# A change to a kernel

A Trainium2 kernel in raw Bass. Each change is traced through the code before it is run; then its result is given, and at the end why.

## The inputs

From the reference program:

~~~python
kernel_name = 'mk_lm_tower_d1_tok_ids256_r4_b7be50'
~~~

The reference program's inputs, by name, type and shape:

~~~text
x: int32 [2, 2048]
L0_tok_ple_table: float32 [32000, 512]
L0_attn_ln_g: float32 [64]
L0_attn_ln_b: float32 [64]
L0_attn_in_w: float32 [256, 64]
L0_attn_conv_w: float32 [128, 4]
L0_attn_conv_b: float32 [128]
L0_attn_out_w: float32 [64, 256]
L0_attn_f_in_w: float32 [256, 128]
L0_attn_f_conv_w: float32 [128, 4]
L0_attn_f_conv_b: float32 [128]
L0_attn_f_xproj_w: float32 [40, 128]
L0_attn_f_dt_w: float32 [128, 8]
L0_attn_f_dt_b: float32 [128]
L0_attn_f_Alog: float32 [128, 16]
L0_attn_f_D: float32 [128]
L0_attn_f_out_w: float32 [128, 128]
L0_attn_b_in_w: float32 [256, 128]
L0_attn_b_conv_w: float32 [128, 4]
L0_attn_b_conv_b: float32 [128]
L0_attn_b_xproj_w: float32 [40, 128]
L0_attn_b_dt_w: float32 [128, 8]
L0_attn_b_dt_b: float32 [128]
L0_attn_b_Alog: float32 [128, 16]
L0_attn_b_D: float32 [128]
L0_attn_b_out_w: float32 [128, 128]
L0_ffn_router_w: float32 [32, 64]
L0_ffn_router_b: float32 [32]
L0_ffn_W1: float32 [32, 64, 16]
L0_ffn_b1: float32 [32, 16]
L0_ffn_W2: float32 [32, 16, 64]
L0_ffn_b2: float32 [32, 64]
~~~

## The kernel

This version passes the check below. Parts that the changes do not touch are left out, as marked.

~~~python
from contextlib import ExitStack
import numpy as np
import concourse.bass as bass
from concourse import mybir
from concourse.alu_op_type import AluOpType as ALU
ACT = mybir.ActivationFunctionType
F32 = mybir.dt.float32
BF16 = mybir.dt.bfloat16
I32 = mybir.dt.int32
AX = mybir.AxisListType.X
P = 128
T = 512
NQ = 4
NR = 4
BIG = float(2.0 ** 120)
EPS = 1e-5
REV = slice(None, None, -1)
class Chain:
    def __init__(self, eng, sem):
        self.eng, self.sem, self.base, self.k = eng, sem, 0, 0
    def mark(self, ins):
        ins.then_inc(self.sem, 1)
        self.k += 1
    def wait(self):
        self.eng.wait_ge(self.sem, self.base + self.k)
    def step(self, ins):
        self.mark(ins)
        self.wait()
    def loop(self, start, end, body, per):
        base, k0 = self.base, self.k
        with self.eng.Fori(start, end) as i:
            self.base, self.k = base + k0 + (i - start) * per, 0
            body(i)
            assert self.k == per, self.k
        self.base, self.k = base, k0 + (end - start) * per
def build(nc, ins, out):
    x, table = ins["x"], ins["L0_tok_ple_table"]
    B, L = x.shape
    V, HID = table.shape
    DM = ins["L0_attn_ln_g"].shape[0]
    DH = ins["L0_attn_conv_w"].shape[0]
    NS = ins["L0_attn_f_Alog"].shape[1]
    R = ins["L0_attn_f_dt_w"].shape[1]
    E, _, H = ins["L0_ffn_W1"].shape
    SLICE = 3
    NTOK = B * L
    TILES = NTOK // P
    TB = TILES // B
    TC = T // P
    NCH = NTOK // T
    CB = L // T
    NBLK = E * H // P
    UNITS = 2 * NCH
    ARENA = 88 * 256
    DIRS = ("f", "b")
    assert DH == P and NQ * 32 == DH and NR * 4 == NS and 2 * DM == P
    with ExitStack() as ctx:
        def sb(name, shape, dt=F32):
            return ctx.enter_context(nc.sbuf_tensor(name, shape, dt))
        sems = {}
        def sem(name):
            if name not in sems:
                sems[name] = ctx.enter_context(nc.semaphore(name))
            return sems[name]
        ps = ctx.enter_context(nc.psum_tensor("ps", [P, 8, T], F32))
        bc_dram = nc.dram_tensor("bc_dram", (2, 2 * NS, NTOK), F32, kind="Internal").ap()
# ... lines 67 to 69 left out
        wT = sb("wT", [P, 16, P])
        gate_wT = sb("gate_wT", [DM, P])
        router_wT = sb("router_wT", [DM + 1, E])
# ... lines 73 to 81 left out
        w1 = sb("w1", [DM, E, H])
        b1 = sb("b1", [P, NBLK])
        w2 = sb("w2", [P, NBLK, DM])
        b2 = sb("b2", [E, DM])
        pick = sb("pick", [E + 1, NBLK, P], BF16)
        rank = sb("rank", [P, E])
# ... lines 88 to 90 left out
        gate = sb("gate", [P, NTOK])
        PADW = L + 3
        xs = sb("xs", [P, 2, B, PADW])
# ... lines 94 to 97 left out
        ohTb = sb("ohTb", [E + 1, T], BF16)
        arena = sb("arena", [P, ARENA])
        def carve(of, at, *shape, rows=P):
            n = int(np.prod(shape))
            v = of[0:rows, at:at + n]
            if len(shape) > 1:
                names = "abcd"[:len(shape)]
                v = v.rearrange(f"p ({' '.join(names)}) -> p {' '.join(names)}",
                                **{k: s for k, s in zip(names, shape)})
            return v, at + n
# ... lines 108 to 137 left out
        hc, a = carve(arena, a, 2, NR, T)
        rep, a = carve(arena, a, B, 2, NR, T)
        assert a <= ARENA
        EXTRA = 2 * T + 4 * TC * DM
        extra = sb("extra", [P, EXTRA])
        bc_sb, _ = carve(extra, 0, 2, T, rows=2 * NS)
        ga, a = carve(extra, 0, 2, T)
        h1, a = carve(extra, a, TC, DM)
        sq3, a = carve(extra, a, TC, DM)
        lg, a = carve(extra, a, TC, E)
        oh, a = carve(extra, a, TC, E)
        mx, a = carve(extra, a, TC)
        mx2, a = carve(extra, a, TC)
        assert a <= EXTRA
        xs0 = xs[:, 0].rearrange("p d w -> p (d w)")
        hid, a = carve(xs0, 0, NBLK, T)
        xfT, a = carve(xs0, a, T, rows=DM + 1)
        ohT, a = carve(xs0, a, T, rows=E)
        h1b, a = carve(xs0, a, TC, DM)
        xc3, a = carve(xs0, a, TC, DM)
        xf, a = carve(xs0, a, TC, DM)
        fin, a = carve(xs0, a, TC, DM)
        assert a <= 2 * PADW
        def conv_wT(d, k):
            return wT[:, 2 + 4 * d + k, :]
        def flat(ap):
            return ap.rearrange("p a b -> p (a b)")
        A = lambda n: ins["L0_attn_" + n]
        loads = []
        def load(dst, src):
            loads.append((dst, src))
# ... lines 169 to 187 left out
        F = lambda n: ins["L0_ffn_" + n]
# ... lines 189 to 195 left out
        NLN = 2 * B
        UPD = NCH
        PAIR = 2 * NQ * NR
        def bank(b, tile):
            return 3 + (NQ * NR * b + tile) % 3
        def bank_age(b, tile):
            at = NQ * NR * b + tile
            return next(n for n in range(1, PAIR) if (at - n) % PAIR % 3 == at % 3)
        SIDE, SIDE2 = 2, 7
        def xs_at(d, i, b, shift=0):
            return xs[:, d, b, bass.ds((i - CB * d) * T + shift, T)]
        def z_at(d, i, b):
            return z[:, d, bass.ds((i - CB * d) * T + b * L, T)]
        def follows(d, i, b):
            if b == 0:
                return d, i, 1
            return (1 if isinstance(i, int) and i == CB - 1 else d), i + 1, 0
        def is_unit(i, b, *units):
            return isinstance(i, int) and 2 * i + b in units
        def a2_items(i, b):
            u = 2 * i + b
            if isinstance(i, int) and i == CB - 1:
                return [(u + UPD, 1, i + CB, b)]
            return [(u * 2 + 2, 0, i + 1, b), (u * 2 + 3, 1, i + CB, b)]
        def a2_before(i, b):
            if is_unit(i, b, 0):
                return None
            pi, pb = (i, 0) if b else (i - 1, 1)
            m = (pi * 2 + pb) + UPD if isinstance(pi, int) and pi == CB - 1 else (pi * 2 + pb) * 2 + 3
            return m, 1, pi + CB, pb
        def c_chunk(i, b, lag):
            bb = (b + lag) % 2
            j = i - CB - (lag - b + 1) // 2
            m = j * 2 + bb
            return None if isinstance(m, int) and not 0 <= m < NCH else (m, j, bb)
        def tokens(j, bb):
            return j * -1 + (CB * bb + CB - 1)
        def wait(eng, name, value):
            if not (isinstance(value, int) and value <= 0):
                eng.wait_ge(sem(name), value)
# ... lines 236 to 246 left out
            def body(i):
                unit(1, i, 1)
                unit(1, i + 1, 0)
# ... lines 250 to 261 left out
            def store_bc(item, d, i, b):
                k = b if isinstance(i, int) and i == 0 else d
                to = bc_dram[d, :, bass.ds(i * T + (b * L - CB * d * T), T)]
                sp.wait_ge(sem("bc_in_sbuf"), item + 1)
                sp.dma_start(to, bc_sb[:, k, :]) \
                  .then_inc(sem(f"bc_in_dram_{k}"), 16)
# ... lines 268 to 280 left out
            def store(m, j, bb):
                to = out.rearrange("b (t p) d -> p (b t) d", p=P)[:, bass.ds(tokens(j, bb) * TC, TC), :]
                sp.wait_ge(sem("fin_ready"), m + 2)
                sp.dma_start(to, fin) \
                  .then_inc(sem("out_done"), 16)
# ... lines 286 to 289 left out
            def unit(d, i, b):
                if not is_unit(i, b, 0, UNITS - 1):
                    load_rep(*follows(d, i, b))
                if d == 0 or is_unit(i, b, UPD):
                    if a2_before(i, b):
                        store_bc(*a2_before(i, b))
                if d == 0 and not (isinstance(i, int) and i == CB - 1):
                    store_bc(*a2_items(i, b)[0])
                if d and c_chunk(i, b, 3):
                    store(*c_chunk(i, b, 3))
# ... lines 300 to 302 left out
            sp.wait_ge(sem("out_done"), 16 * (NCH + 1))
# ... lines 304 to 306 left out
            def fill_where(view, pattern, base, fill):
                ch.step(pool.affine_select(out=view, in_=view, compare_op=ALU.not_equal, fill=fill,
                                           base=base, pattern=pattern, channel_multiplier=1))
# ... lines 310 to 329 left out
            def softplus(unit, b):
                pool.wait_ge(sem("sp_c"), unit + 1)
                pool.tensor_tensor(l_, l_, e_, ALU.subtract).then_inc(sem("sp_log1p"), 1)
                pool.wait_ge(sem("sp_log1p"), unit + 1)
                pool.tensor_tensor(dt[:, b], v_, l_, ALU.add).then_inc(sem("dt_ready"), 1)
            def by_c(i, b, q):
                done = (2 * i + b) * NQ + q
                if q == 0:
                    pool.wait_ge(sem(f"rep_in_{b}"), i * 64 + 64)
                if not (is_unit(i, b, 0) and q < 2):
                    pool.wait_ge(sem("summed"), done - 1)
                pool.wait_ge(sem("scans"), done * NR + NR)
                pool.tensor_tensor(flat(hc[:, q % 2]), flat(hs[:, q % 2]), flat(rep[:, b, 1]), ALU.mult) \
                    .then_inc(sem("hc_ready"), 1)
            def unit(d, i, b):
                for q in range(NQ):
                    by_c(i, b, q)
                    if q == 0 and not is_unit(i, b, UNITS - 1):
                        softplus(2 * i + b + 1, 1 - b)
# ... lines 349 to 351 left out
        def _(pe):
# ... lines 353 to 357 left out
            def turn(slot, src, at=0):
                k, m = src.shape[0], src.shape[1]
                return pe.transpose(ps[0:m, slot // 4, (slot % 4) * P + at:(slot % 4) * P + at + k],
                                    src, ident[0:k, 0:k])
# ... lines 362 to 383 left out
                def turn_chunk(c):
                    n = CB * b + c
                    if n >= 2:
                        pe.wait_ge(sem("uT_act"), n - 1)
                        pe.wait_ge(sem("uT_dve"), n - 1)
                    for t in range(TC):
                        tr = pe.transpose(ps[:, c % 2, t * P:t * P + P], flat(u2d[:, TB * b + TC * c + t]), ident[:])
                    tr.then_inc(sem("turned"), 1)
# ... lines 392 to 408 left out
            def a2_conv(m, d, i, b):
                wait(pe, "bc_in_sbuf", m)
                for k in range(4):
                    mm = pe.matmul(ps[:, SIDE, :], conv_wT(d, k), xs_at(d, i, b, k),
                                   start=(k == 0), stop=(k == 3))
                mm.then_inc(sem("xs_ps"), 1)
            def a2_z(m, d, i, b, free):
                wait(pe, *free)
                pe.matmul(ps[:, SIDE2, :], wT[:, 10 + d, :], xs_at(d, i, b, 3),
                          start=True, stop=True).then_inc(sem("z_ps"), 1)
            def a2_bc(m, d, i, b):
                pe.wait_ge(sem("xs_ready"), m + 1)
                pe.matmul(ps[:, SIDE, :], wT[:, 15, :],
                          xs_at(d, i, b), start=True, stop=True).then_inc(sem("bc_ps"), 1)
            for b in range(B):
                stage_a1(b)
            pe.wait_ge(sem("act_ready"), NCH)
            pe.wait_ge(sem("act_r_ready"), NCH)
            pe.wait_ge(sem("gate_ready"), NCH)
            for b in range(B):
                a2_conv(b, 0, 0, b)
                a2_z(b, 0, 0, b, ("z_ready", b))
                a2_bc(b, 0, 0, b)
            def pre(d, i, b, free):
                wait(pe, *free)
                pe.matmul(ps[:, SIDE2, :], dtproj[:, d, :], xs_at(d, i, b), start=True, stop=True) \
                  .then_inc(sem("pre_ps"), 1)
            def spread_group(i, b, q):
                done = (2 * i + b) * NQ + q
                if q == 0:
                    pe.wait_ge(sem("du_ready"), 2 * i + b + 1)
                wait(pe, "dbu_ready", done)
                pe.matmul(ps[:, 1, :], spread[:, q, :], du[:, b], start=True, stop=True) \
                  .then_inc(sem("du_spread"), 1)
                if q == 0:
                    pe.wait_ge(sem("dt_ready"), 2 * i + b + 1)
                wait(pe, "decay_ready", done * NR)
                pe.matmul(ps[:, 0, :], spread[:, q, :], dt[:, b], start=True, stop=True) \
                  .then_inc(sem("dt_spread"), 1)
            def nsum(d, i, b, q):
                if q == 0:
                    wait(pe, "yz_ready", 2 * i + b)
                    pe.matmul(ps[:, 6, :], skip[:, d, :], xs_at(d, i, b),
                              start=True, stop=False, skip_group_check=True)
                pe.wait_ge(sem("hc_ready"), (2 * i + b) * NQ + q + 1)
                for r in range(NR):
                    mm = pe.matmul(ps[32 * q:32 * q + 32, 6, :], fold[:], hc[:, q % 2, r],
                                   start=False, stop=(r == NR - 1), skip_group_check=True)
                mm.then_inc(sem("summed"), 1)
            def c_front(s, m, j, bb):
                if s == 3:
                    wait(pe, "softplus_a", m + UPD + 3 if not isinstance(m, int) else min(m + UPD + 3, UNITS))
                    wait(pe, "logits_read", m)
                    pe.matmul(ps[:, SIDE2, :], wT[:, 12, :], z[:, 0, bass.ds(tokens(j, bb) * T, T)],
                              start=True, stop=True).then_inc(sem("dir_out"), 1)
                if s == 4:
                    pe.wait_ge(sem("gated"), m * 2 + 1)
                    pe.wait_ge(sem("yz_ready"), m + UPD + 1)
                    pe.matmul(ps[:, SIDE2, :], wT[:, 13, :], z[:, 1, bass.ds(j * T + bb * L, T)],
                              start=True, stop=True).then_inc(sem("dir_out"), 1)
                if s == 5:
                    pe.wait_ge(sem("gated"), m * 2 + 2)
                    for t in range(TC):
                        for d in range(2):
                            mm = pe.matmul(ps[:, SIDE2, t * DM:t * DM + DM], ga[:, d, t * P:t * P + P],
                                           wT[:, 14, DM * d:DM * d + DM], start=(d == 0), stop=(d == 1))
                    mm.then_inc(sem("attn_ps"), 1)
            def c_middle(s, m, j, bb):
                if s == 1:
                    if isinstance(m, int) and m >= NCH - 3:
                        pe.wait_ge(sem("h1_sum"), m + 1)
                    else:
                        pe.wait_ge(sem("softplus_a"), m + UPD + 4)
                    pe.wait_ge(sem("xf_ready"), m + 1)
                    for h in range(TC // 2):
                        tr = pe.transpose(ps[:, SIDE2, h * P:h * P + P], flat(xf[:, 2 * h:2 * h + 2]), ident[:])
                    tr.then_inc(sem("xfT_ps"), 1)
                if s == 2:
                    pe.wait_ge(sem("xfT_ready"), m * 2 + 2)
                    for t in range(TC):
                        mm = pe.matmul(ps[:, SIDE2, t * E:t * E + E], xfT[:, t * P:t * P + P], router_wT[:],
                                       start=True, stop=True)
                    mm.then_inc(sem("logits_ps"), 1)
                if s == 3:
                    pe.wait_ge(sem("choice_ready"), m + 1)
                    pe.wait_ge(sem("fin_ready"), m + 1)
                    for t in range(TC):
                        tr = pe.transpose(ps[0:E, SIDE, t * P:t * P + P], oh[:, t], ident[:])
                    tr.then_inc(sem("choice_ps"), 1)
                if s >= 4:
                    k = s - 4
                    if k == 0:
                        pe.wait_ge(sem("choiceT_bf16"), m + 1)
                    else:
                        pe.wait_ge(sem("hidden"), m * NBLK + k)
                    pe.matmul(ps[:, SIDE, :], pick[:, k, :], ohTb[:], start=True, stop=False)
                    pe.matmul(ps[:, SIDE, :], w1[:, 8 * k:8 * k + 8, :].rearrange("p e h -> p (e h)"),
                              xfT[0:DM, :], start=False, stop=True).then_inc(sem("hidden_ps"), 1)
            def c_end(s, m, j, bb):
                if s < 2:
                    if s == 0:
                        pe.wait_ge(sem("hidden"), m * NBLK + NBLK)
                    for t in range(2 * s, 2 * s + 2):
                        for k in range(NBLK):
                            pe.matmul(ps[:, SIDE, t * DM:t * DM + DM], hid[:, k, t * P:t * P + P], w2[:, k, :],
                                      start=(k == 0), stop=False)
                        mm = pe.matmul(ps[:, SIDE, t * DM:t * DM + DM], ohT[:, t * P:t * P + P], b2[:],
                                       start=False, stop=True)
                    if s == 1:
                        mm.then_inc(sem("moe_ps"), 1)
            def c_slot(i, b, s):
                for lag, step in ((3, c_end), (2, c_middle), (1, c_front)):
                    if c_chunk(i, b, lag):
                        step(s, *c_chunk(i, b, lag))
            def unit(d, i, b):
                nd, ni, nb = follows(d, i, b)
                for s in range(2 * NQ):
                    q = s // 2
                    if s % 2 == 0:
                        spread_group(i, b, q)
                    elif q >= 2:
                        nsum(d, i, b, q - 2)
                    elif b:
                        nsum(d, i, 0, q + 2)
                    elif not is_unit(i, b, 0):
                        nsum(0 if is_unit(i, b, UPD) else d, i - 1, 1, q + 2)
                    if s == 0 and not is_unit(i, b, UNITS - 1):
                        if d == 0:
                            items = a2_items(i, b)
                            pre(nd, ni, nb, ("z_ready", items[0][0]))
                        elif is_unit(i, b, UPD, UPD + 1):
                            pre(nd, ni, nb, ("z_ready", 2 * UPD))
                        else:
                            pre(nd, ni, nb, ("h1_sum", (i - CB) * 2 + b - 1))
                    if d == 0 or is_unit(i, b, UPD):
                        if s == 0 and a2_before(i, b):
                            a2_bc(*a2_before(i, b))
                    if d == 0:
                        items = a2_items(i, b)
                        read = ("softplus_a", 2 * i + b + 2)
                        if len(items) == 2:
                            if s == 1:
                                a2_conv(*items[0])
                                a2_z(*items[0], read)
                            if s == 4:
                                a2_bc(*items[0])
                        if s == 5:
                            a2_conv(*items[-1])
                            a2_z(*items[-1], ("z_ready", items[-1][0]) if len(items) == 2 else read)
                    else:
                        c_slot(i, b, s)
            pe.wait_ge(sem("z_ready"), B)
            pre(0, 0, 0, ("z_ready", B))
            units(pe, unit)
# ... lines 563 to 568 left out
        def _(act_e):
            def ln_squares(ordinal, xc, sq):
                act_e.wait_ge(sem("ln_centred"), ordinal)
                act_e.activation(sq, xc, ACT.Square).then_inc(sem("ln_squares"), 1)
            def ln_rsqrt(ordinal, width):
                act_e.wait_ge(sem("ln_sumsq"), ordinal)
                act_e.activation(lns[:, 2, 0:width], lns[:, 1, 0:width], ACT.Ln, scale=1.0 / DM,
                                 bias=eps[:, 0:1]).then_inc(sem("ln_log"), 1)
                act_e.wait_ge(sem("ln_log"), ordinal)
                act_e.activation(lns[:, 3, 0:width], lns[:, 2, 0:width], ACT.Exp, scale=-0.5) \
                     .then_inc(sem("ln_rsqrt"), 1)
            def exp_ln_tables():
                act_e.preload_act_table_set("natural_log_exp_and_others")
# ... lines 582 to 606 left out
            def a2_silus(m, d, i, b):
                act_e.wait_ge(sem("xs_ps"), m + 1)
                act_e.wait_ge(sem("z_ps"), m + 1)
                act_e.activation(xs_at(d, i, b), ps[:, SIDE, :], ACT.Silu,
                                 bias=conv_b[:, 1 + d:2 + d]).then_inc(sem("xs_ready"), 1)
                act_e.activation(z_at(d, i, b), ps[:, SIDE2, :], ACT.Silu) \
                     .then_inc(sem("z_ready"), 1)
            def layernorm(ordinal):
                ln_squares(ordinal, flat(xc), flat(sq))
                ln_rsqrt(ordinal, TB)
# ... lines 617 to 625 left out
            def softplus(d, i, b, first=False):
# ... lines 627 to 631 left out
                act_e.activation(w_, ps[:, SIDE2, :], ACT.Abs, bias=dt_b[:, d:d + 1]).then_inc(sem("softplus_a"), 1)
                act_e.wait_ge(sem("softplus_a"), unit + 1)
                act_e.activation(e_, w_, ACT.Exp, scale=-1.0).then_inc(sem("softplus_e"), 1)
                act_e.wait_ge(sem("softplus_e"), unit + 1)
                act_e.activation(w_, e_, ACT.Identity, bias=1.0).then_inc(sem("softplus_w"), 1)
                act_e.wait_ge(sem("softplus_w"), unit + 1)
                act_e.activation(l_, w_, ACT.Ln).then_inc(sem("softplus_l"), 1)
            def decays(d, i, b, q, half):
                done = (2 * i + b) * NQ + q
                if half == 0:
                    act_e.wait_ge(sem("dt_spread"), done + 1)
                for r in range(2 * half, 2 * half + 2):
                    tile = NR * q + r
                    if not (is_unit(i, b, 0) and tile < 3):
                        act_e.wait_ge(sem("scans"), done * NR + r + 1 - bank_age(b, tile))
                    act_e.activation(ps[:, bank(b, tile), :], ps[:, 0, :], ACT.Exp,
                                     scale=negA[:, d, q, r:r + 1]).then_inc(sem("decay_ready"), 1)
            def c_front(s, m, j, bb):
                if s == 5:
                    ln_squares(m + (NLN + 1), flat(xc3), flat(sq3))
                if s == 6:
                    ln_rsqrt(m + (NLN + 1), TC)
            def c_middle(s, m, j, bb):
                if s == 1:
                    act_e.wait_ge(sem("xfT_ps"), m + 1)
                    for h in range(2):
                        act_e.activation(
                            xfT[0:DM, :].rearrange("p (g h t) -> p g h t", h=2, t=P)[:, :, h],
                            ps[DM * h:DM * h + DM, SIDE2, 0:T // 2].rearrange("p (g t) -> p g t", t=P),
                            ACT.Copy).then_inc(sem("xfT_ready"), 1)
                if s == 3:
                    act_e.wait_ge(sem("choiceT"), m + 1)
                    act_e.activation(ohTb[0:E, :], ohT, ACT.Copy).then_inc(sem("choiceT_bf16"), 1)
                if s >= 4:
                    k = s - 4
                    act_e.wait_ge(sem("hidden_ps"), m * NBLK + k + 1)
                    act_e.activation(hid[:, k, :], ps[:, SIDE, :], ACT.Relu, bias=b1[:, k:k + 1]) \
                         .then_inc(sem("hidden"), 1)
            def c_slot(i, b, s):
                for lag, step in ((2, c_middle), (1, c_front)):
                    if c_chunk(i, b, lag):
                        step(s, *c_chunk(i, b, lag))
            def unit(d, i, b):
                for s in range(2 * NQ):
                    decays(d, i, b, s // 2, s % 2)
                    if s == 1 and not is_unit(i, b, UNITS - 1):
                        softplus(*follows(d, i, b))
                    if d == 0:
                        items = a2_items(i, b)
                        if s == 3 and len(items) == 2:
                            a2_silus(*items[0])
                            exp_ln_tables()
                        if s == 7:
                            a2_silus(*items[-1])
                            exp_ln_tables()
                    else:
                        c_slot(i, b, s)
# ... lines 689 to 694 left out
        def _(dve):
            ch = Chain(dve, sem("dve_step"))
# ... lines 697 to 739 left out
            def small(k, width):
                return lns[:, k, 0:width]
            def ln_centre(src, xc, width):
                ch.step(dve.tensor_reduce(small(0, width), src, AX, ALU.add))
                ch.step(dve.tensor_scalar(small(0, width), small(0, width), 1.0 / DM, None, ALU.mult))
                dve.tensor_tensor(xc, src, small(0, width).unsqueeze(2).broadcast_to([P, width, DM]),
                                  ALU.subtract).then_inc(sem("ln_centred"), 1)
            def ln_var(ordinal, sq, width):
                dve.wait_ge(sem("ln_squares"), ordinal)
                dve.tensor_reduce(small(1, width), sq, AX, ALU.add).then_inc(sem("ln_sumsq"), 1)
                dve.wait_ge(sem("ln_sumsq"), ordinal)
                ch.mark(dve.tensor_scalar(small(4, width), small(1, width), 1.0 / DM, EPS, ALU.mult, ALU.add))
            def ln_scale(ordinal, xc, width, outs):
                dve.wait_ge(sem("ln_rsqrt"), ordinal)
                r, t, y = small(3, width), small(5, width), small(6, width)
                ch.step(dve.tensor_tensor(t, r, r, ALU.mult))
                ch.step(dve.tensor_tensor(t, t, small(4, width), ALU.mult))
                ch.step(dve.tensor_scalar(t, t, -0.5, 1.5, ALU.mult, ALU.add))
                ch.step(dve.tensor_tensor(y, t, r, ALU.mult))
                wide = y.unsqueeze(2).broadcast_to([P, width, DM])
                for o in outs[:-1]:
                    ch.mark(dve.tensor_tensor(o, xc, wide, ALU.mult))
                return dve.tensor_tensor(outs[-1], xc, wide, ALU.mult)
            LN_STEPS = 7
# ... lines 764 to 781 left out
            def softplus_c(unit):
                dve.wait_ge(sem("softplus_l"), unit + 1)
                dve.scalar_tensor_tensor(e_, w_, -1.0, e_, ALU.add, ALU.subtract).then_inc(sem("sp_c"), 1)
            def dt_times_u(d, i, b):
                dve.wait_ge(sem("dt_ready"), 2 * i + b + 1)
                dve.tensor_tensor(du[:, b], dt[:, b], xs_at(d, i, b), ALU.mult).then_inc(sem("du_ready"), 1)
            def keep_last(g, d, b, q):
                dve.wait_ge(sem("scans"), g * NR + NR)
                dve.tensor_copy(carry[:, d, b, q], hs[:, q % 2, :, T - 1]).then_inc(sem("carried"), 1)
            def group_input(d, i, b, q):
                g = (2 * i + b) * NQ + q
                if q:
                    keep_last(g - 1, d, b, q - 1)
                elif not is_unit(i, b, 0):
                    keep_last(g - 1, 0 if is_unit(i, b, UPD) else d, 1 - b, NQ - 1)
                dve.wait_ge(sem("du_spread"), g + 1)
                if q == 0:
                    dve.wait_ge(sem(f"rep_in_{b}"), i * 64 + 64)
                dve.tensor_tensor(dbu, ps[:, 1, :].unsqueeze(1).broadcast_to([P, NR, T]), rep[:, b, 0],
                                  ALU.mult).then_inc(sem("dbu_ready"), 1)
            def group_scans(d, i, b, q):
                g = (2 * i + b) * NQ + q
                if not (isinstance(i, int) and i in (0, CB)):
                    dve.wait_ge(sem("carried"), g - 2 * NQ + 1)
                if not (is_unit(i, b, 0) and q < 2):
                    dve.wait_ge(sem("hc_ready"), g - 1)
                dve.wait_ge(sem("dbu_ready"), g + 1)
                for r in range(NR):
                    dve.wait_ge(sem("decay_ready"), g * NR + r + 1)
                    dve.tensor_tensor_scan(hs[:, q % 2, r], ps[:, bank(b, NR * q + r), :], dbu[:, r],
                                           carry[:, d, b, q, r:r + 1], ALU.mult, ALU.add) \
                       .then_inc(sem("scans"), 1)
            def y_by_z(d, i, b):
                unit = 2 * i + b
                dve.wait_ge(sem("summed"), unit * NQ + NQ)
                zc = z_at(d, i, b)
                dve.tensor_tensor(zc, ps[:, 6, :], zc, ALU.mult).then_inc(sem("yz_ready"), 1)
            def bc_out(m, d, i, b):
                k = b if isinstance(i, int) and i == 0 else d
                dve.wait_ge(sem("bc_ps"), m + 1)
                if not (isinstance(m, int) and m < 2):
                    before = i * 2 + b - 1 if d == 0 else (i - CB) * 2 + b + 1
                    dve.wait_ge(sem(f"bc_in_dram_{k}"), before * 16)
                dve.tensor_copy(bc_sb[:, k, :], ps[2 * NS * d:2 * NS * d + 2 * NS, SIDE, :]) \
                   .then_inc(sem("bc_in_sbuf"), 1)
            def c_front(s, m, j, bb):
                if s in (3, 4):
                    d = s - 3
                    dve.wait_ge(sem("dir_out"), m * 2 + d + 1)
                    if isinstance(m, int) and m == 0:
                        dve.wait_ge(sem(f"bc_in_dram_{d}"), 16 * (NCH - 1 + 2 * d))
                    elif d == 0:
                        dve.wait_ge(sem("attn_ps"), m)
                    dve.tensor_tensor(ga[:, d], ps[:, SIDE2, :] if d == 0 else ps[:, SIDE2, REV],
                                      gate[:, bass.ds(tokens(j, bb) * T, T)], ALU.mult).then_inc(sem("gated"), 1)
                if s == 5:
                    dve.wait_ge(sem("attn_ps"), m + 1)
                    dve.tensor_tensor(flat(h1), ps[:, SIDE2, 0:TC * DM], flat(x0[:, bass.ds(tokens(j, bb) * TC, TC), :]),
                                      ALU.add).then_inc(sem("h1_sum"), 1)
                    dve.wait_ge(sem("h1_sum"), m + 1)
                    ln_centre(h1, xc3, TC)
                if s == 6:
                    ln_var(m + (NLN + 1), sq3, TC)
                if s == 7:
                    ln_scale(m + (NLN + 1), xc3, TC, [xf]).then_inc(sem("xf_ready"), 1)
            def c_middle(s, m, j, bb):
                if s == 2:
                    dve.wait_ge(sem("logits_ps"), m + 1)
                    dve.tensor_copy(flat(lg), ps[:, SIDE2, 0:TC * E]).then_inc(sem("logits_read"), 1)
                    dve.wait_ge(sem("logits_read"), m + 1)
                    ch.step(dve.tensor_reduce(mx, lg, AX, ALU.max))
                    ch.step(dve.tensor_tensor(lg, lg, mx.unsqueeze(2).broadcast_to([P, TC, E]), ALU.is_equal))
                    ch.step(dve.tensor_tensor(lg, lg, rank[:].unsqueeze(1).broadcast_to([P, TC, E]), ALU.mult))
                    ch.step(dve.tensor_reduce(mx2, lg, AX, ALU.max))
                    dve.tensor_tensor(oh, lg, mx2.unsqueeze(2).broadcast_to([P, TC, E]), ALU.is_equal) \
                       .then_inc(sem("choice_ready"), 1)
                    ch.mark(dve.tensor_copy(h1b, h1))
                if s == 3:
                    dve.wait_ge(sem("choice_ps"), m + 1)
                    dve.tensor_copy(ohT, ps[0:E, SIDE, :]).then_inc(sem("choiceT"), 1)
            C_MARKS = LN_STEPS + 5
            def c_end(s, m, j, bb):
                if s == 1:
                    dve.wait_ge(sem("moe_ps"), m + 1)
                    dve.wait_ge(sem("out_done"), m * 16 + 16)
                    dve.scalar_tensor_tensor(flat(fin), ps[:, SIDE, 0:TC * DM], 0.0, flat(h1b),
                                             ALU.max, ALU.add).then_inc(sem("fin_ready"), 1)
            def c_slot(i, b, s):
                for lag, step in ((3, c_end), (2, c_middle), (1, c_front)):
                    if c_chunk(i, b, lag):
                        step(s, *c_chunk(i, b, lag))
            def unit(d, i, b):
                for s in range(2 * NQ):
                    q = s // 2
                    if s % 2 == 0:
                        group_input(d, i, b, q)
                    else:
                        group_scans(d, i, b, q)
                    if s == 3:
                        if b:
                            y_by_z(d, i, 0)
                        elif not is_unit(i, b, 0):
                            y_by_z(0 if is_unit(i, b, UPD) else d, i - 1, 1)
                        if not is_unit(i, b, UNITS - 1):
                            softplus_c(2 * i + b + 1)
                    if s == 5 and not is_unit(i, b, UNITS - 1):
                        dt_times_u(*follows(d, i, b))
                    if d == 0 or is_unit(i, b, UPD):
                        if s == 1 and a2_before(i, b):
                            bc_out(*a2_before(i, b))
                    if d == 0 and s == 4 and len(a2_items(i, b)) == 2:
                        bc_out(*a2_items(i, b)[0])
                    if d:
                        c_slot(i, b, s)
                if is_unit(i, b, UPD - 1):
                    dve.wait_ge(sem("summed"), NQ * UPD - 2)
                    ch.step(dve.memset(xfT[DM:DM + 1, :], 1.0))
                    dve.memset(fin, 0.0).then_inc(sem("out_done"), 16)
                    dve.wait_ge(sem("out_done"), 16)
                    dve.memset(ohTb[E:E + 1, :], 1.0).then_inc(sem("fin_ready"), 1)
            def loop(start, end, body):
                ch.loop(start, end, body, 2 * C_MARKS)
# ... lines 904 to 912 left out
_INS = ["x", "L0_tok_ple_table"] + ["L0_attn_" + n for n in (
# ... lines 914 to 917 left out
def kernel(**inputs):
# ... lines 919 to 922 left out
    for name in _INS:
        a = np.ascontiguousarray(inputs[name])
        arrays[f"in_{name}"] = a
        aps[name] = nc.dram_tensor(f"in_{name}", a.shape, mybir.dt.from_np(a.dtype), kind="ExternalInput").ap()
    B, L = inputs["x"].shape
    out = nc.dram_tensor("out_h", (B, L, inputs["L0_attn_ln_g"].shape[0]), F32, kind="ExternalOutput").ap()
# ... lines 929 to 932 left out
~~~

## The check

Each version is built for the chip and then run in the instruction-level simulator with its race detector on. The run must end, and the outputs must be finite and agree with the reference within bounds. A version can fail by a data race, a semaphore race, a deadlock, NaN or inf, wrong values, a read of memory that it has not written, or a refusal by the build. The simulator fills memory that was never written with NaN and refuses most reads of bytes that still belong to an earlier tile.

## Change 1, to the kernel above

~~~diff
--- before.py
+++ after.py
@@ -138,25 +138,26 @@
         hc, a = carve(arena, a, 2, NR, T)
         rep, a = carve(arena, a, B, 2, NR, T)
         assert a <= ARENA
-        EXTRA = 2 * T + 4 * TC * DM
+        EXTRA = 2 * T + 6 * TC * DM
         extra = sb("extra", [P, EXTRA])
         bc_sb, _ = carve(extra, 0, 2, T, rows=2 * NS)
         ga, a = carve(extra, 0, 2, T)
         h1, a = carve(extra, a, TC, DM)
+        xf, a = carve(extra, a, TC, DM)
+        fin, a = carve(extra, a, TC, DM)
         sq3, a = carve(extra, a, TC, DM)
         lg, a = carve(extra, a, TC, E)
+        eq, a = carve(extra, a, TC, E)
         oh, a = carve(extra, a, TC, E)
         mx, a = carve(extra, a, TC)
         mx2, a = carve(extra, a, TC)
         assert a <= EXTRA
         xs0 = xs[:, 0].rearrange("p d w -> p (d w)")
         hid, a = carve(xs0, 0, NBLK, T)
-        xfT, a = carve(xs0, a, T, rows=DM + 1)
+        xfT, a = carve(xs0, a, B, T, rows=DM + 1)
         ohT, a = carve(xs0, a, T, rows=E)
         h1b, a = carve(xs0, a, TC, DM)
         xc3, a = carve(xs0, a, TC, DM)
-        xf, a = carve(xs0, a, TC, DM)
-        fin, a = carve(xs0, a, TC, DM)
         assert a <= 2 * PADW
         def conv_wT(d, k):
             return wT[:, 2 + 4 * d + k, :]
@@ -433,13 +434,15 @@
                 wait(pe, *free)
                 pe.matmul(ps[:, SIDE2, :], dtproj[:, d, :], xs_at(d, i, b), start=True, stop=True) \
                   .then_inc(sem("pre_ps"), 1)
-            def spread_group(i, b, q):
+            def spread_du(i, b, q):
                 done = (2 * i + b) * NQ + q
                 if q == 0:
                     pe.wait_ge(sem("du_ready"), 2 * i + b + 1)
                 wait(pe, "dbu_ready", done)
                 pe.matmul(ps[:, 1, :], spread[:, q, :], du[:, b], start=True, stop=True) \
                   .then_inc(sem("du_spread"), 1)
+            def spread_dt(i, b, q):
+                done = (2 * i + b) * NQ + q
                 if q == 0:
                     pe.wait_ge(sem("dt_ready"), 2 * i + b + 1)
                 wait(pe, "decay_ready", done * NR)
@@ -456,17 +459,15 @@
                                    start=False, stop=(r == NR - 1), skip_group_check=True)
                 mm.then_inc(sem("summed"), 1)
             def c_front(s, m, j, bb):
-                if s == 3:
-                    wait(pe, "softplus_a", m + UPD + 3 if not isinstance(m, int) else min(m + UPD + 3, UNITS))
+                if s == 5:
+                    wait(pe, "fin_ready", m)
+                    pe.matmul(ps[:, SIDE, :], wT[:, 12, :], z[:, 0, bass.ds(tokens(j, bb) * T, T)],
+                              start=True, stop=True).then_inc(sem("dir_out"), 1)
                     wait(pe, "logits_read", m)
-                    pe.matmul(ps[:, SIDE2, :], wT[:, 12, :], z[:, 0, bass.ds(tokens(j, bb) * T, T)],
-                              start=True, stop=True).then_inc(sem("dir_out"), 1)
-                if s == 4:
-                    pe.wait_ge(sem("gated"), m * 2 + 1)
                     pe.wait_ge(sem("yz_ready"), m + UPD + 1)
                     pe.matmul(ps[:, SIDE2, :], wT[:, 13, :], z[:, 1, bass.ds(j * T + bb * L, T)],
                               start=True, stop=True).then_inc(sem("dir_out"), 1)
-                if s == 5:
+                if s == 7:
                     pe.wait_ge(sem("gated"), m * 2 + 2)
                     for t in range(TC):
                         for d in range(2):
@@ -474,87 +475,87 @@
                                            wT[:, 14, DM * d:DM * d + DM], start=(d == 0), stop=(d == 1))
                     mm.then_inc(sem("attn_ps"), 1)
             def c_middle(s, m, j, bb):
-                if s == 1:
-                    if isinstance(m, int) and m >= NCH - 3:
-                        pe.wait_ge(sem("h1_sum"), m + 1)
-                    else:
-                        pe.wait_ge(sem("softplus_a"), m + UPD + 4)
+                if s == 3:
+                    pe.wait_ge(sem("softplus_a"), m + UPD + 4 if not isinstance(m, int) else min(m + UPD + 4, UNITS))
                     pe.wait_ge(sem("xf_ready"), m + 1)
                     for h in range(TC // 2):
                         tr = pe.transpose(ps[:, SIDE2, h * P:h * P + P], flat(xf[:, 2 * h:2 * h + 2]), ident[:])
                     tr.then_inc(sem("xfT_ps"), 1)
-                if s == 2:
+                if s == 4:
                     pe.wait_ge(sem("xfT_ready"), m * 2 + 2)
                     for t in range(TC):
-                        mm = pe.matmul(ps[:, SIDE2, t * E:t * E + E], xfT[:, t * P:t * P + P], router_wT[:],
+                        mm = pe.matmul(ps[:, SIDE2, t * E:t * E + E], xfT[:, bb, t * P:t * P + P], router_wT[:],
                                        start=True, stop=True)
                     mm.then_inc(sem("logits_ps"), 1)
-                if s == 3:
+                if s == 7:
                     pe.wait_ge(sem("choice_ready"), m + 1)
-                    pe.wait_ge(sem("fin_ready"), m + 1)
+                    if isinstance(m, int) and m == NCH - 1:
+                        pe.wait_ge(sem("fin_ready"), m + 1)
+                    else:
+                        pe.wait_ge(sem("gated"), m * 2 + 3)
                     for t in range(TC):
                         tr = pe.transpose(ps[0:E, SIDE, t * P:t * P + P], oh[:, t], ident[:])
                     tr.then_inc(sem("choice_ps"), 1)
-                if s >= 4:
-                    k = s - 4
-                    if k == 0:
+            def c_end(s, m, j, bb):
+                if s < NBLK:
+                    if s == 0:
+                        pe.wait_ge(sem("choiceT"), m + 1)
                         pe.wait_ge(sem("choiceT_bf16"), m + 1)
                     else:
-                        pe.wait_ge(sem("hidden"), m * NBLK + k)
-                    pe.matmul(ps[:, SIDE, :], pick[:, k, :], ohTb[:], start=True, stop=False)
-                    pe.matmul(ps[:, SIDE, :], w1[:, 8 * k:8 * k + 8, :].rearrange("p e h -> p (e h)"),
-                              xfT[0:DM, :], start=False, stop=True).then_inc(sem("hidden_ps"), 1)
-            def c_end(s, m, j, bb):
-                if s < 2:
-                    if s == 0:
-                        pe.wait_ge(sem("hidden"), m * NBLK + NBLK)
-                    for t in range(2 * s, 2 * s + 2):
+                        pe.wait_ge(sem("hidden"), m * NBLK + s)
+                    pe.matmul(ps[:, SIDE, :], pick[:, s, :], ohTb[:], start=True, stop=False)
+                    pe.matmul(ps[:, SIDE, :], w1[:, 8 * s:8 * s + 8, :].rearrange("p e h -> p (e h)"),
+                              xfT[0:DM, bb, :], start=False, stop=True).then_inc(sem("hidden_ps"), 1)
+                if s == NBLK:
+                    pe.wait_ge(sem("hidden"), m * NBLK + NBLK)
+                    for t in range(TC):
                         for k in range(NBLK):
                             pe.matmul(ps[:, SIDE, t * DM:t * DM + DM], hid[:, k, t * P:t * P + P], w2[:, k, :],
                                       start=(k == 0), stop=False)
                         mm = pe.matmul(ps[:, SIDE, t * DM:t * DM + DM], ohT[:, t * P:t * P + P], b2[:],
                                        start=False, stop=True)
-                    if s == 1:
-                        mm.then_inc(sem("moe_ps"), 1)
+                    mm.then_inc(sem("moe_ps"), 1)
             def c_slot(i, b, s):
                 for lag, step in ((3, c_end), (2, c_middle), (1, c_front)):
                     if c_chunk(i, b, lag):
                         step(s, *c_chunk(i, b, lag))
             def unit(d, i, b):
-                nd, ni, nb = follows(d, i, b)
                 for s in range(2 * NQ):
                     q = s // 2
                     if s % 2 == 0:
-                        spread_group(i, b, q)
-                    elif q >= 2:
-                        nsum(d, i, b, q - 2)
-                    elif b:
-                        nsum(d, i, 0, q + 2)
-                    elif not is_unit(i, b, 0):
-                        nsum(0 if is_unit(i, b, UPD) else d, i - 1, 1, q + 2)
-                    if s == 0 and not is_unit(i, b, UNITS - 1):
+                        spread_du(i, b, q)
+                    else:
+                        spread_dt(i, b, q)
+                        if q >= 2:
+                            nsum(d, i, b, q - 2)
+                        elif b:
+                            nsum(d, i, 0, q + 2)
+                        elif not is_unit(i, b, 0):
+                            nsum(0 if is_unit(i, b, UPD) else d, i - 1, 1, q + 2)
+                    if s == 1 and not is_unit(i, b, UNITS - 1):
                         if d == 0:
-                            items = a2_items(i, b)
-                            pre(nd, ni, nb, ("z_ready", items[0][0]))
+                            free = ("z_ready", a2_items(i, b)[0][0])
                         elif is_unit(i, b, UPD, UPD + 1):
-                            pre(nd, ni, nb, ("z_ready", 2 * UPD))
+                            free = ("z_ready", 2 * UPD)
                         else:
-                            pre(nd, ni, nb, ("h1_sum", (i - CB) * 2 + b - 1))
-                    if d == 0 or is_unit(i, b, UPD):
-                        if s == 0 and a2_before(i, b):
-                            a2_bc(*a2_before(i, b))
+                            free = ("h1_sum", (i - CB) * 2 + b - 1)
+                        pre(*follows(d, i, b), free)
+                    if s == 1 and (d == 0 or is_unit(i, b, UPD)) and a2_before(i, b):
+                        a2_bc(*a2_before(i, b))
                     if d == 0:
                         items = a2_items(i, b)
                         read = ("softplus_a", 2 * i + b + 2)
                         if len(items) == 2:
-                            if s == 1:
+                            if s == 2:
+                                a2_z(*items[0], read)
+                            if s == 3:
                                 a2_conv(*items[0])
-                                a2_z(*items[0], read)
-                            if s == 4:
+                            if s == 5:
                                 a2_bc(*items[0])
-                        if s == 5:
+                        if s == 6:
+                            a2_z(*items[-1], ("z_ready", items[-1][0]) if len(items) == 2 else read)
+                        if s == 7:
                             a2_conv(*items[-1])
-                            a2_z(*items[-1], ("z_ready", items[-1][0]) if len(items) == 2 else read)
                     else:
                         c_slot(i, b, s)
             pe.wait_ge(sem("z_ready"), B)
@@ -646,29 +647,31 @@
                         act_e.wait_ge(sem("scans"), done * NR + r + 1 - bank_age(b, tile))
                     act_e.activation(ps[:, bank(b, tile), :], ps[:, 0, :], ACT.Exp,
                                      scale=negA[:, d, q, r:r + 1]).then_inc(sem("decay_ready"), 1)
-            def c_front(s, m, j, bb):
-                if s == 5:
-                    ln_squares(m + (NLN + 1), flat(xc3), flat(sq3))
-                if s == 6:
+            def c_middle(s, m, j, bb):
+                if s == 0:
                     ln_rsqrt(m + (NLN + 1), TC)
-            def c_middle(s, m, j, bb):
-                if s == 1:
+                if s == 3:
                     act_e.wait_ge(sem("xfT_ps"), m + 1)
                     for h in range(2):
                         act_e.activation(
-                            xfT[0:DM, :].rearrange("p (g h t) -> p g h t", h=2, t=P)[:, :, h],
+                            xfT[0:DM, bb, :].rearrange("p (g h t) -> p g h t", h=2, t=P)[:, :, h],
                             ps[DM * h:DM * h + DM, SIDE2, 0:T // 2].rearrange("p (g t) -> p g t", t=P),
                             ACT.Copy).then_inc(sem("xfT_ready"), 1)
-                if s == 3:
-                    act_e.wait_ge(sem("choiceT"), m + 1)
-                    act_e.activation(ohTb[0:E, :], ohT, ACT.Copy).then_inc(sem("choiceT_bf16"), 1)
-                if s >= 4:
-                    k = s - 4
-                    act_e.wait_ge(sem("hidden_ps"), m * NBLK + k + 1)
-                    act_e.activation(hid[:, k, :], ps[:, SIDE, :], ACT.Relu, bias=b1[:, k:k + 1]) \
+                if s == 4:
+                    act_e.wait_ge(sem("logits_ps"), m + 1)
+                    wait(act_e, "choice_ready", m)
+                    act_e.activation(flat(lg), ps[:, SIDE2, 0:TC * E], ACT.Copy).then_inc(sem("logits_read"), 1)
+                if s == 7:
+                    act_e.wait_ge(sem("choice_ps"), m + 1)
+                    act_e.activation(ohT, ps[0:E, SIDE, :], ACT.Copy).then_inc(sem("choiceT"), 1)
+                    act_e.activation(ohTb[0:E, :], ps[0:E, SIDE, :], ACT.Copy).then_inc(sem("choiceT_bf16"), 1)
+            def c_end(s, m, j, bb):
+                if s < NBLK:
+                    act_e.wait_ge(sem("hidden_ps"), m * NBLK + s + 1)
+                    act_e.activation(hid[:, s, :], ps[:, SIDE, :], ACT.Relu, bias=b1[:, s:s + 1]) \
                          .then_inc(sem("hidden"), 1)
             def c_slot(i, b, s):
-                for lag, step in ((2, c_middle), (1, c_front)):
+                for lag, step in ((3, c_end), (2, c_middle)):
                     if c_chunk(i, b, lag):
                         step(s, *c_chunk(i, b, lag))
             def unit(d, i, b):
@@ -825,45 +828,44 @@
                 dve.tensor_copy(bc_sb[:, k, :], ps[2 * NS * d:2 * NS * d + 2 * NS, SIDE, :]) \
                    .then_inc(sem("bc_in_sbuf"), 1)
             def c_front(s, m, j, bb):
-                if s in (3, 4):
-                    d = s - 3
-                    dve.wait_ge(sem("dir_out"), m * 2 + d + 1)
-                    if isinstance(m, int) and m == 0:
-                        dve.wait_ge(sem(f"bc_in_dram_{d}"), 16 * (NCH - 1 + 2 * d))
-                    elif d == 0:
-                        dve.wait_ge(sem("attn_ps"), m)
-                    dve.tensor_tensor(ga[:, d], ps[:, SIDE2, :] if d == 0 else ps[:, SIDE2, REV],
-                                      gate[:, bass.ds(tokens(j, bb) * T, T)], ALU.mult).then_inc(sem("gated"), 1)
                 if s == 5:
+                    for d in range(2):
+                        dve.wait_ge(sem("dir_out"), m * 2 + d + 1)
+                        if isinstance(m, int) and m == 0:
+                            dve.wait_ge(sem(f"bc_in_dram_{d}"), 16 * (NCH - 1 + 2 * d))
+                        elif d == 0:
+                            dve.wait_ge(sem("attn_ps"), m)
+                        dve.tensor_tensor(ga[:, d], ps[:, SIDE, :] if d == 0 else ps[:, SIDE2, REV],
+                                          gate[:, bass.ds(tokens(j, bb) * T, T)], ALU.mult) \
+                           .then_inc(sem("gated"), 1)
+                if s == 7:
                     dve.wait_ge(sem("attn_ps"), m + 1)
                     dve.tensor_tensor(flat(h1), ps[:, SIDE2, 0:TC * DM], flat(x0[:, bass.ds(tokens(j, bb) * TC, TC), :]),
                                       ALU.add).then_inc(sem("h1_sum"), 1)
                     dve.wait_ge(sem("h1_sum"), m + 1)
                     ln_centre(h1, xc3, TC)
-                if s == 6:
+                    dve.wait_ge(sem("ln_centred"), m + (NLN + 1))
+                    dve.tensor_tensor(flat(sq3), flat(xc3), flat(xc3), ALU.mult).then_inc(sem("ln_squares"), 1)
                     ln_var(m + (NLN + 1), sq3, TC)
-                if s == 7:
+            def c_middle(s, m, j, bb):
+                if s == 1:
                     ln_scale(m + (NLN + 1), xc3, TC, [xf]).then_inc(sem("xf_ready"), 1)
-            def c_middle(s, m, j, bb):
-                if s == 2:
-                    dve.wait_ge(sem("logits_ps"), m + 1)
-                    dve.tensor_copy(flat(lg), ps[:, SIDE2, 0:TC * E]).then_inc(sem("logits_read"), 1)
+                if s == 5:
                     dve.wait_ge(sem("logits_read"), m + 1)
                     ch.step(dve.tensor_reduce(mx, lg, AX, ALU.max))
-                    ch.step(dve.tensor_tensor(lg, lg, mx.unsqueeze(2).broadcast_to([P, TC, E]), ALU.is_equal))
-                    ch.step(dve.tensor_tensor(lg, lg, rank[:].unsqueeze(1).broadcast_to([P, TC, E]), ALU.mult))
-                    ch.step(dve.tensor_reduce(mx2, lg, AX, ALU.max))
-                    dve.tensor_tensor(oh, lg, mx2.unsqueeze(2).broadcast_to([P, TC, E]), ALU.is_equal) \
+                    ch.step(dve.tensor_tensor(eq, lg, mx.unsqueeze(2).broadcast_to([P, TC, E]), ALU.is_equal))
+                    ch.step(dve.tensor_tensor(eq, eq, rank[:].unsqueeze(1).broadcast_to([P, TC, E]), ALU.mult))
+                    ch.step(dve.tensor_reduce(mx2, eq, AX, ALU.max))
+                    dve.tensor_tensor(oh, eq, mx2.unsqueeze(2).broadcast_to([P, TC, E]), ALU.is_equal) \
                        .then_inc(sem("choice_ready"), 1)
                     ch.mark(dve.tensor_copy(h1b, h1))
-                if s == 3:
-                    dve.wait_ge(sem("choice_ps"), m + 1)
-                    dve.tensor_copy(ohT, ps[0:E, SIDE, :]).then_inc(sem("choiceT"), 1)
             C_MARKS = LN_STEPS + 5
             def c_end(s, m, j, bb):
-                if s == 1:
+                if s == NBLK:
                     dve.wait_ge(sem("moe_ps"), m + 1)
                     dve.wait_ge(sem("out_done"), m * 16 + 16)
+                    if isinstance(m, int) and m == NCH - 1:
+                        ch.wait()
                     dve.scalar_tensor_tensor(flat(fin), ps[:, SIDE, 0:TC * DM], 0.0, flat(h1b),
                                              ALU.max, ALU.add).then_inc(sem("fin_ready"), 1)
             def c_slot(i, b, s):
@@ -887,15 +889,15 @@
                     if s == 5 and not is_unit(i, b, UNITS - 1):
                         dt_times_u(*follows(d, i, b))
                     if d == 0 or is_unit(i, b, UPD):
-                        if s == 1 and a2_before(i, b):
+                        if s == 2 and a2_before(i, b):
                             bc_out(*a2_before(i, b))
-                    if d == 0 and s == 4 and len(a2_items(i, b)) == 2:
+                    if d == 0 and s == 6 and len(a2_items(i, b)) == 2:
                         bc_out(*a2_items(i, b)[0])
                     if d:
                         c_slot(i, b, s)
                 if is_unit(i, b, UPD - 1):
                     dve.wait_ge(sem("summed"), NQ * UPD - 2)
-                    ch.step(dve.memset(xfT[DM:DM + 1, :], 1.0))
+                    ch.step(dve.memset(xfT[DM:DM + 1], 1.0))
                     dve.memset(fin, 0.0).then_inc(sem("out_done"), 16)
                     dve.wait_ge(sem("out_done"), 16)
                     dve.memset(ohTb[E:E + 1, :], 1.0).then_inc(sem("fin_ready"), 1)
~~~

### Trace

1. The hunks in order:
 - Carving: EXTRA grows by 2·TC·DM; `xf`, `fin` move from xs0 to extra; `eq` is new; `xfT` becomes [DM+1, B, T].
 - PE: `spread_group` splits into `spread_du` (even s) and `spread_dt` (odd s).
 - PE c_front: both projections at s=5, the first into SIDE (bank 2), the second into SIDE2 (bank 7); attention at s=7.
 - PE c_middle: steps 3, 4, 7. c_end: hidden blocks at s<NBLK, moe at s=NBLK.
 - PE unit: pre at s=1, a2 steps moved.
 - ACT: squares dropped, rsqrt in c_middle s=0, logits copy into `lg`, choice copies into `ohT` and `ohTb`, Relu in c_end.
 - DVE: gating at s=5; h1, centre, squares and var at s=7; scale in c_middle s=1; choice at s=5; fin at s=NBLK; bc_out moved; memset covers both xfT halves.

2. Space. T=512, TC=4, DM=64, so TC·DM=256. EXTRA=1024+1536=2560 floats. Carves: ga 1024, h1, xf, fin, sq3 1024 gives 2048, then 3·TC·E+8 = 12E+8. H=NBLK·P/E, and `8*k:8*k+8` over e with 8·H=128 gives H=16, E=8·NBLK. s>=4 with k=s-4 covered all blocks before, so NBLK=4, E=32: 12·32+8=392, total 2440, fits 2560. xs0: hid 2048, xfT 1024, ohT 512, h1b 256, xc3 256 = 4096 against 2·(L+3). The old sum was 2048+512+512+1024=4096, the same, so it fits. SBUF growth is 2 KiB, small.

3. Who occupied the new `xf` and `fin` bytes? bc_sb is extra 0..1023 only, so they are free. At UNIT UPD-1 DVE clears fin and xfT. The xs0 memory is direction 0's xs, read by PE `nsum` skip for the last forward units. The skip of (CB-1,1) is emitted with q=0: its nsum runs at unit UPD-1, s=5. The memset waits `summed` >= NQ·UPD-2, which covers q=0 and q=1 of unit UPD-1 since before that unit it is 4(UPD-1), plus 2. The skip matmul precedes q=0's sum, so it is read. `xs_at(0,...)` in du is read before `du_ready` rises, and PE waits for `du_ready` in `spread_du` before it raises the `summed` that the memset waits for. xfT now spans 2560 words to 3071 as well; all xs0 users are done by the same argument.
 Is conv for d=0 finished? Its last item ran earlier in PE order than that skip.

4. Chunk timing. lag 1 at unit u=2i+b handles m=u-UPD-1; lag 2 gives u-UPD-2; lag 3 gives u-UPD-3. For i=CB,b=1, lag 1: bb=0, j=0, m=0. For i=CB+1,b=0, lag 1: bb=1, j=1-1=0, m=1. So bb=m%2, and xfT's half alternates by m.
 xfT half bb: written by c_middle(m) at unit m+UPD+2 s=3, read by c_end(m) in unit m+UPD+3 s<4; rewritten by m+2 at unit m+UPD+4 s=3. ACT waits `xfT_ps` m+3, and PE emits that transpose after c_end(m)'s hidden matmuls, which start and complete in program order. ACT also had waited for hidden_ps. Closed.

5. Bank 2 (SIDE) in a backward unit, chunk front m, middle m-1, end m-2. PE: s=0..3 hidden_ps of m-2, each waiting `hidden`; s=4 moe; s=5 `dir_out` for d=0; s=7 choice transpose of m-1.
 Hidden s=0 overwrites the choice transpose read by ACT twice: waits `choiceT` and `choiceT_bf16` at m+1. Good. Moe waits hidden NBLK. Projection waits `fin_ready` >= m: fin_ready count is 1 (memset) + completed fins. c_end(m-2) raises it to m. At m=0, no wait; m=1 waits 1, the memset. Good; bank 2 at m=0 was last read by bc_out. Last a2_before at UPD s=1, read by DVE at UPD s=2; PE at UPD+1 s=5 comes after waits on dbu_ready of UPD+1, which DVE issues after bc_out; DVE strict FIFO plus completed later dbu implies it. More explicitly `du_ready`.
 Choice transpose of m'=m-1 waits `gated` >= 2m'+3 = 2m+1: d=0 of m gated, bank 2 read. For m'=NCH-1 the front is absent; it waits fin_ready >= NCH, which is c_end(NCH-2) done. Good.

6. Bank 7 (SIDE2). PE order per unit: s=1 pre; s=3 xfT transpose (m-1); s=4 logits; s=5 d=1 projection; s=7 attention.
 Pre at unit u=UPD+1+m waits h1_sum >= (i-CB)·2+b-1 = m: h1 of m-1 read. Good. At UPD, UPD+1 it waits z_ready 2·UPD. Total items: 0..2UPD-1 when UPD=NCH; good.
 xfT transpose for m' at unit m'+UPD+2 waits softplus_a >= m'+UPD+4. Softplus for unit v makes count v+1; pre in unit u is for u+1, count u+2 = m'+UPD+4. Good. When int and last: unit UNITS-1 has no pre, min gives UNITS. Then at m'=NCH-3: unit UNITS-1 since UPD=NCH gives m'+UPD+2=2NCH-1; needs min(2NCH+1,2NCH)=2NCH fine, but there also h1_sum of the last attention must have been read. In unit UNITS-1 SIDE2 held attention of m'=NCH-3... front there is m=NCH-2, the previous unit's attention m=NCH-3, read by h1. xf_ready m'+1 = NCH-2 covers chunk NCH-3, after its h1. Good. In virtual units past UNITS-1 xf_ready again orders it.
 Logits wait xfT_ready 2m'+2, covering transposes read. d=1 projection waits `logits_read` >= m, i.e. m'=m-1 read. Attention waits gated 2m+2. PSUM single banks: transposes 2·128 columns and logits 4·32. Good.

7. c_end's ohT and ohTb rewritten at s=7 by ACT for m-1; moe of m-2 read ohT at s=4. ACT waits choice_ps, later in PE order than the moe. Closed. ohT written from PSUM to SBUF by ACT, E=32 partitions, legal. `ohTb[E]` row memset: covered by hidden's waits through fin_ready? PE m=0 hidden follows `fin_ready` >= 1 at m=1 front (unit UPD+2 s=5). Covered.

8. `ga[:, 0]` rewritten with attn_ps >= m: attention m-1 done. ga[:,1] follows in order after it. At m=0 bc_in_dram_0 >= 16(NCH-1), bc_in_dram_1 >= 16(NCH+1). Store counts unchanged. z for d=1 projection waits yz_ready m+UPD+1; DVE's y_by_z of unit UPD+m is in unit UPD+m+1 s=3, before s=5. z for d=0 is forward z of tokens from earlier: fewer waits now. z(0) for m=0 uses tokens of last forward chunk, yz done in unit UPD s=3 or before; PE in unit UPD waited yz_ready >= UPD at nsum. `nsum(..., q=0)` at UPD waits yz_ready 2i+b=UPD. Good.

9. `lg`: ACT writes with `choice_ready` >= m, i.e. oh of m-1 done; mx reduce and eq read lg before it with steps. Good. `eq` is rewritten by DVE after a step in the next unit; `oh` reading eq earlier, then eq written after several steps and semaphore waits. `oh` rewritten at s=5 for m while PE read it for m-1 at s=7 of the prior unit: DVE waits logits_read m+1, via ACT, logits_ps m+1 after choice_ps in PE order. Good.
 h1b: c_middle(m) copies at unit m+UPD+2 s=5, then c_end(m) at s=4 of the next, h1 rewritten by front m+1 at s=7 after s=5's copy. h1b is rewritten by m+1 at s=5 after fin at s=4. The RAW on h1b closes through a later ch.step in the following unit; the last has ch.wait.

10. h1b for m<NCH-1: mark is covered by the front/middle steps of later work: c_slot order in unit m+UPD+3: c_end at s=4, but c_middle(m+1) at s=1 runs ln_scale with steps. Front m+1 s=7 also steps. Good; last lacks both, hence the ch.wait. NCH-2: middle NCH-1 ln_scale at s=1 exists.

11. LN: squares on DVE: does `ln_squares` get increments from ACT before and DVE now? All ACT increments (NLN) completed before DVE's; ln_var waits m+NLN+1. Chunk m's DVE increment follows. sq3 WAR is closed by DVE's wait on `ln_sumsq` in ln_var. Ch step in ln_var is a mark for small(4); ln_scale steps cover it before use: t·small(4) after a step. xf WAR: PE transpose of m-1 at unit m+UPD+1 s=3; ln_scale m at unit m+UPD+2 s=1 follows logits_read of m-1. Good. xc3: ACT no longer reads it. lns slot 3 (rsqrt): ACT s=0 writes for m after ln_sumsq; DVE readers at s=1 of prior, before. C_MARKS per slot: ln_centre 2 + var 1 + scale 4 + xf none = 7, choice 4+1=5. Total 12 per unit over middle and front, unchanged. But loop asserts per-body 24, and non-steady units are outside; the loop body units must both have fronts and middles.

12. Loop start. units' loop bounds are left out. Wherever c_chunk with symbolic i is never None, c_end, c_middle and c_front run in full, so the count stays 24. `m` symbolic in `wait(pe, "fin_ready", m)` is at least 1.

13. Deadlock check. PE s=5 waits fin_ready m, from DVE s=4 c_end, which waits moe_ps (PE s=4) and out_done m·16+16; store waits fin_ready m+2 and is emitted by sp in the same unit. SP in unit u first does load_rep (follows), whose gates are left out. fin for m-2 waits out_done of the store of m-3, emitted a unit earlier. Fine. PE s=7 choice waits choice_ready (DVE s=5) fine. DVE s=5 needs PE s=5 dir_out and logits_read; middle runs before front: c_slot puts c_middle first, logits_read by ACT s=4. ACT s=4 decays need dt_spread of q=2 on PE s=5. PE s=5: spread_dt(q=2), nsum, then fin_ready, then `logits_read` of m-1: ACT decays at s=4 wait dt_spread q=2, already issued; ok. ACT s=3: decays q=1 half 1, then xfT_ps (PE s=3 waits softplus_a, ACT s=1). Good.
 ACT s=7 waits choice_ps: PE s=7 order is spread_dt(3), nsum, c_middle choice waits gated, then attention. DVE s=5 gated precedes s=7. DVE s=7 scans q=3 need decays from ACT s=6,7, before ACT's choice. Fine.
 PE s=1: spread_dt waits decay_ready done·NR; pre follows nsum q=2 of previous, needing hc_ready, needing scans of the previous unit; fine. DVE s=3 softplus_c waits softplus_l from ACT s=1, needing PE pre at s=1, which waits h1_sum m from DVE's prior unit. Fine.

14. Forward a2. PE s=2 a2_z waits softplus_a (pre s=1, ACT s=1); a2_conv at s=3 into bank 2 waits `bc_in_sbuf` m; that item m-1 is a2_before, PE s=1 bc, DVE s=2. ACT a2_silus at s=3 waits xs_ps, z_ps: decays at s=3 need only s=1's dt. PE s=5 a2_bc waits xs_ready; bc_out DVE s=6. PE s=6 z waits z_ready; s=7 conv waits bc_in_sbuf from DVE s=6, whose group_input(3) needs du_spread at PE s=6 earlier. ACT s=7 silus. Next unit s=1 bc. For DVE s=2: bc_out waits bc_ps from PE s=1 and bc_in_dram from SP. SP order: store_bc(a2_before) waits bc_in_sbuf. load_rep for the following unit precedes it; its rep needs the bc stores of the earlier item, and for the last forward item that runs at UPD. No cycle visible. pre at s=1 with z_ready items[0][0]: z of a2_before done by ACT s=7 prior; good. pre reads xs_at(follows) stored by xs_ready before z_ready, ACT FIFO.

15. Weighing. The riskiest access is bank 2's new projection against the fin read, closed by `wait(pe, "fin_ready", m)`; the choice transpose is closed by `gated` at m*2+3. No fault was found on the printed lines. Residual risk sits in left-out loops and in semaphore accounting. The forecast is a pass.

Verdict before the run: it passes the check (chance of passing: 77 in 100).

### Result

The version passed the check.

## Why change 1 passed

A near version failed with a data race:

~~~text
RaceCondition: Single-core race (core 0)
READ(xs) without proper synchronization with prior op WRITE(xs) which is DVE instruction #706, but this READ is only synchronized with DVE instructions through #705.
Prior Instruction I-5401 : DVE TensorCopy out=[dt.float32@xs_set+3584:[[8204, 128], [1, 256]]] in=[dt.float32@extra_set+1024:[[2560, 128], [1, 256]]]  update:S[dve_step]++1
[cut]
~~~

From that version to this one:

~~~diff
--- before.py
+++ after.py
@@ -865,4 +865,6 @@
                     dve.wait_ge(sem("moe_ps"), m + 1)
                     dve.wait_ge(sem("out_done"), m * 16 + 16)
+                    if isinstance(m, int) and m == NCH - 1:
+                        ch.wait()
                     dve.scalar_tensor_tensor(flat(fin), ps[:, SIDE, 0:TC * DM], 0.0, flat(h1b),
                                              ALU.max, ALU.add).then_inc(sem("fin_ready"), 1)
~~~

The place most easily broken is `h1b`. `ch.mark(dve.tensor_copy(h1b, h1))` raises `dve_step` but waits for nothing, and `c_end` reads `flat(h1b)` into `fin`. In the old kernel DVE issued the `ohT` copy after it. The `choiceT` increment of that copy fed the ACT copy, the hidden matmuls and `moe_ps`, so the wait on `moe_ps` also covered the `h1b` copy. The change gives the `ohT` copy to ACT. For the last chunk, the latest DVE increment on the chain to `moe_ps` is now `choice_ready`, raised by the `oh` instruction just before the `h1b` copy. For earlier chunks the choice transpose also waits `gated` at `m * 2 + 3`, which DVE raises after that copy.

For earlier chunks, chain steps of later work lie between copy and read: `ln_centre` at s=7 of the next chunk's front, and `ln_scale` at s=1. For `m == NCH - 1` there is no later front or middle, so only the new `ch.wait()` orders the read.

The near version lacks it. Its message names a DVE TensorCopy from `extra_set+1024`, which is `h1` after `ga`'s 1024 words, to `xs_set+3584`, which is `h1b` after 2048+1024+512. DVE #706 is unsynchronized while #705, likely the `oh` instruction, is covered. The reader is likely the last `scalar_tensor_tensor`. The rule is the message's; the Trainium skill likewise says that the DRAIN does not make a same-engine read-after-write safe.

On a chip. No chip run of this version is shown, and a pass in the simulator leaves that open.

The trace in hindsight. The forecast was right. Steps 9 and 10 decided it: the last chunk lacks both later sources of steps, "hence the ch.wait". They did not say that the old `choiceT` increment on DVE had given this order, and step 15 ranked bank 2 as riskier.

Step 14 is false in "decays at s=3 need only s=1's dt": s=3 is q=1, whose `dt_spread` PE issues at its own s=3, before `a2_conv`; no cycle follows. Step 5 is false in "each waiting `hidden`": s=0 waits `choiceT` and `choiceT_bf16`, as its later line says. Step 3 is false in "DVE clears fin and xfT": `fin` is set to 0.0, but of `xfT` only row `DM` is written, with 1.0.

Steps 12 and 13 leaned on the left-out `units` and `load_rep`; the pass settles the mark count and deadlock doubts for this simulated run.

To carry over. When a copy or other producer moves from one engine to another, check which unwaited earlier instructions of the old engine its semaphore also covered, and test the last trip, where no later chain step fills the gap.
